# A change to a kernel

A Trainium2 kernel in raw Bass. Each change is traced through the code before it is run; then its result is given, and at the end why.

## The inputs

From the reference program:

~~~python
kernel_name = 'mk_gnn_resnorm_d2_gnn_r32_96ece6'
~~~

The reference program's inputs, by name, type and shape:

~~~text
x: float32 [3125, 256]
src: int32 [50000]
dst: int32 [50000]
edge_type_64: int32 [50000]
edge_weight: float32 [50000]
L0_gnn_W1: float32 [4, 256, 256]
L0_gnn_b1: float32 [4, 256]
L0_gnn_W2: float32 [4, 256, 64]
L0_gnn_b2: float32 [4, 64]
L0_gnn_attn_w: float32 [4, 129, 1]
L0_gnn_attn_b: float32 [4, 1]
L1_gnn_query_emb: float32 [256]
L1_gnn_Wq: float32 [256, 256]
L1_gnn_bq: float32 [256]
L1_gnn_Wk: float32 [256, 256]
L1_gnn_bk: float32 [256]
L1_gnn_Wv: float32 [256, 256]
L1_gnn_bv: float32 [256]
L1_gnn_rel_w: float32 [64, 64]
L1_gnn_Wo: float32 [256, 256]
L1_gnn_bo: float32 [256]
L1_gnn_gamma: float32 [256]
L1_gnn_beta: float32 [256]
~~~

## The kernel

This version passes the check below. Parts that the changes do not touch are left out, as marked.

~~~python
from contextlib import ExitStack
import concourse.bass as bass
from concourse import mybir
ALU = mybir.AluOpType
ACT = mybir.ActivationFunctionType
AX = mybir.AxisListType
F32 = mybir.dt.float32
BF16 = mybir.dt.bfloat16
I32 = mybir.dt.int32
U32 = mybir.dt.uint32
I16 = mybir.dt.int16
P = 128
N, E = 3125, 50000
D, HEADS, HD, RELS = 256, 4, 64, 64
HID = 256
NW = -(-N // P)
# ... lines 17 to 21 left out
TPG = 2
GE = TPG * P
NG = (E + NW * (GE - 1)) // GE
NT = NG * TPG
SL = 4
# ... lines 27 to 29 left out
SCRAP = TRASH + P
ROWW = 264
VROW = 260
FH = HD + 2
# ... lines 34 to 45 left out
def allocators(nc, ctx, stage):
    numbers = []
    def sb(name, shape, dt):
        return ctx.enter_context(nc.sbuf_tensor(f"{stage}_{name}", shape, dt))
    def psum(name, shape):
        return ctx.enter_context(nc.psum_tensor(f"{stage}_{name}", shape, F32))
# ... lines 52 to 55 left out
    def sems(names):
        return named(**{n: sem(n) for n in names.split()})
    def slot_sems(names):
        return [[sem(f"{n}_{b}") for b in range(SL)] for n in names.split()]
# ... lines 60 to 63 left out
    return sb, psum, sems, slot_sems
def prepare(nc, i, t):
    with ExitStack() as ctx:
        sb, psum, sems, slot_sems = allocators(nc, ctx, "prepare")
# ... lines 68 to 113 left out
        ps_f = [psum(f"ps_f{b}", [P, 512]) for b in range(2)]
        ps_c = psum("ps_c", [P, 512])
        s = sems("pad_set const_set ident_set tri_set x_in w_in e_in prep w2x_set x_turned xt_copied hid_made "
                       "hid_kept f_made f_copied f_hi f_res f_mid f_lo x_staged d counted totals")
        with nc.Block() as block:
            @block.sync
            def _(sp):
# ... lines 121 to 135 left out
                for dst_tile, src in ((src_i, i.src), (dst_i, i.dst), (typ_i, i.edge_type_64), (wgt, i.edge_weight)):
                    sp.dma_start(dst_tile[0:P - 1, :], src[0:(P - 1) * EPP].rearrange("(p j) -> p j", p=P - 1)).then_inc(s.e_in, 16)
                    sp.dma_start(dst_tile[P - 1:P, 0:TAIL_EDGES], src[(P - 1) * EPP:E].rearrange("(a j) -> a j", a=1)).then_inc(s.e_in, 16)
            @block.gpsimd
            def _(pool):
# ... lines 141 to 174 left out
                def split_rest(c):
                    for w in range(CW):
# ... lines 177 to 180 left out
                        nc.gpsimd.tensor_tensor(fres[:, b, :], ftmp[:, b, :], hi, ALU.subtract).then_inc(s.f_res, 1)
                        pool.wait_ge(s.f_mid, n + 1)
                        nc.gpsimd.tensor_tensor(lo, fres[:, b, :], mid, ALU.subtract).then_inc(s.f_lo, 1)
                def turn(c):
                    pool.wait_ge(s.x_turned, (c + 1) * CW)
                    pool.tensor_copy(x_now[:, :, :], t.x[:, bass.ds(c * CW + CW, CW), :]).then_inc(s.x_staged, 1)
                    split_rest(c)
# ... lines 188 to 239 left out
            def _(act):
                act.wait_ge(s.w_in, 16 * 7)
                def turn(c):
                    for w in range(CW):
                        act.wait_ge(s.x_turned, c * CW + w + 1)
                        nc.scalar.activation(x_t[:, :, w * P:(w + 1) * P], ps_x[w % 2][:, 0:2 * P].rearrange("p (k n) -> p k n", k=2),
                                             ACT.Copy).then_inc(s.xt_copied, 1)
# ... lines 247 to 253 left out
                    for w in range(CW):
# ... lines 255 to 263 left out
                        nc.scalar.activation(ftmp[:, b, :], ps_f[b][:, 0:HEADS * FH], ACT.Copy).then_inc(s.f_copied, 1)
                        nc.scalar.activation(hi, ps_f[b][:, 0:HEADS * FH], ACT.Copy).then_inc(s.f_hi, 1)
                        act.wait_ge(s.f_res, n + 1)
                        nc.scalar.activation(mid, fres[:, b, :], ACT.Copy).then_inc(s.f_mid, 1)
                rounds(act, CH, turn)
            @block.vector
            def _(dve):
# ... lines 271 to 283 left out
                nc.vector.tensor_copy(w2x[:, :, :, 0:HD], w2[:, :, :, :]).then_inc(s.prep, 1)
                nc.vector.tensor_copy(w2x[:, :, :, HD:FH], dots[:, :, 0:2, :]).then_inc(s.prep, 1)
                nc.vector.tensor_copy(b2x[:, :, 0:HD], b2[:, :, :]).then_inc(s.prep, 1)
                step_done(nc.vector.tensor_copy(b2x[:, :, HD:HD + 1], dots[:, :, 2, 0:1]))
                nc.vector.tensor_copy(t.elem_w[:, :], aw[:, :, 2 * HD]).then_inc(s.prep, 1)
                nc.vector.tensor_tensor(b2x[:, :, HD + 1], dots[:, :, 2, 1], ab[:, :], ALU.add).then_inc(s.prep, 1)
                dve.wait_ge(s.prep, 5)
                dve.sem_inc(s.w2x_set, 1)
# ... lines 292 to 301 left out
                with dve.Fori(0, NW) as k:
                    row = mask[:, bass.ds(k, 1), :].rearrange("p a j -> p (a j)")
                    nc.vector.tensor_scalar(row, t.rec[:, :, 0], win_end[:, bass.ds(k, 1)], None, ALU.is_lt).then_inc(s.d, 1)
                done[0] += NW
                dve.wait_ge(s.d, done[0])
                step_done(nc.vector.tensor_reduce(cnt[:, NW:2 * NW], mask[:, :, :], AX.X, ALU.add))
                before = done[0]
                with dve.Fori(0, NW) as k:
                    row = mask[:, bass.ds(k, 1), :].rearrange("p a j -> p (a j)")
                    rnk = rank[:, bass.ds(k, 1), :].rearrange("p a j -> p (a j)")
                    nc.vector.tensor_scalar(row, t.rec[:, :, 3], win_no[:, bass.ds(k, 1)], None, ALU.is_equal).then_inc(s.d, 1)
                    dve.wait_ge(s.d, 2 * k + before + 1)
                    nc.vector.tensor_tensor_scan(rnk, ones_e[:, :], row, 0.0, ALU.mult, ALU.add).then_inc(s.d, 1)
# ... lines 315 to 322 left out
                step_done(nc.vector.tensor_tensor(tot[:, NW:2 * NW], off[:, 1:NW + 1], off[:, 0:NW], ALU.subtract))
                step_done(nc.vector.tensor_scalar(gi[:, :, :].rearrange("p a k -> p (a k)"), tot[:, :], float(GE - 1), None, ALU.add))
# ... lines 325 to 328 left out
                step_done(nc.vector.tensor_tensor(fst[:, :, :], cum[:, :, :], grp[:, :, :], ALU.subtract))
                step_done(nc.vector.tensor_scalar(base[:, :], fst[:, 0, :], float(GE), -1.0, ALU.mult, ALU.add))
# ... lines 331 to 333 left out
                step_done(nc.vector.tensor_scalar(no_fill[:, 0, :], grp[:, 0, :], 0.0, None, ALU.is_equal))
                step_done(nc.vector.tensor_scalar(no_fill[:, 1, :], fill[:, 1, :], float(NG), None, ALU.is_ge))
                step_done(nc.vector.tensor_scalar(fill[:, :, :], fill[:, :, :], float(GE), None, ALU.mult))
                step_done(nc.vector.tensor_tensor(scrap[:, :, :], scrap[:, :, :], fill[:, :, :], ALU.subtract))
# ... lines 338 to 341 left out
                with dve.Fori(0, NW) as k:
                    row = mask[:, bass.ds(k, 1), :].rearrange("p a j -> p (a j)")
                    rnk = rank[:, bass.ds(k, 1), :].rearrange("p a j -> p (a j)")
                    nc.vector.scalar_tensor_tensor(rnk, rnk, base[:, bass.ds(k, 1)], row, ALU.add, ALU.mult).then_inc(s.d, 1)
                done[0] += NW
                dve.wait_ge(s.d, done[0])
                step_done(nc.vector.tensor_reduce(t.rec[:, :, 5], rank[:, :, :].rearrange("p k j -> p j k"), AX.X, ALU.add))
                def windows_passed(a):
                    step_done(nc.vector.tensor_tensor(reach[:, :, :], g_no[:, :].unsqueeze(2).broadcast_to([P, NG, NW]),
                                                      cum[:, a, :].unsqueeze(1).broadcast_to([P, NG, NW]), ALU.is_ge))
                    step_done(nc.vector.tensor_reduce(acc_f[:, a, :], reach[:, :, :], AX.X, ALU.add))
                    step_done(nc.vector.tensor_scalar(acc_f[:, a, :], acc_f[:, a, :], float(NW - 1), None, ALU.min))
                windows_passed(0)
                step_done(nc.vector.tensor_copy(t.src_win[:, :], acc_f[:, 0, :]))
                windows_passed(1)
                step_done(nc.vector.tensor_copy(t.dst_win[:, :], acc_f[:, 1, :]))
                step_done(nc.vector.tensor_scalar(t.win_base[:, :], acc_f[:, 1, :], float(P), None, ALU.mult))
                step_done(nc.vector.tensor_scalar(t.win_lane[:, :], t.win_base[:, :], t.lane[:, 0:1], None, ALU.add))
                step_done(nc.vector.scalar_tensor_tensor(off[:, 0:NW], fst[:, 1, :], -float(GE), off[:, 0:NW], ALU.mult, ALU.add))
                step_done(nc.vector.tensor_tensor(step[:, 0:NW - 1], off[:, 1:NW], off[:, 0:NW - 1], ALU.subtract))
                step_done(nc.vector.memset(step[:, NW - 1:NW], float(2 * E)))
                step_done(nc.vector.tensor_tensor(reach_o[:, :, :], reach[:, :, :], step[:, :].unsqueeze(1).broadcast_to([P, NG, NW]), ALU.mult))
                step_done(nc.vector.tensor_reduce(acc_f[:, 2, :], reach_o[:, :, :], AX.X, ALU.add))
                step_done(nc.vector.scalar_tensor_tensor(acc_f[:, 3, :], g_no[:, :], float(GE), acc_f[:, 2, :], ALU.mult, ALU.add))
                step_done(nc.vector.tensor_scalar(t.first_edge[:, :], acc_f[:, 3, :], float(E), None, ALU.min))
def edge_tables(nc, i, t):
    with ExitStack() as ctx:
        sb, psum, sems, slot_sems = allocators(nc, ctx, "edge_tables")
        neutral = sb("neutral", [P, TPG, ROWW], F32)
        pad_rec = sb("pad_rec", [P, TPG, 8], F32)
        pad_row = sb("pad_row", [3, GE], I16)
        s = sems("neutral_set written")
        with nc.Block() as block:
            @block.gpsimd
            def _(pool):
                pool.memset(neutral[:, :, 0:D], 0.0).then_inc(s.neutral_set, 1)
                pool.memset(neutral[:, :, D:D + HEADS], -BIG).then_inc(s.neutral_set, 1)
                pool.memset(neutral[:, :, D + HEADS:ROWW], -1.0).then_inc(s.neutral_set, 1)
                pool.memset(pad_rec[:, :, :], float(NO_NODE)).then_inc(s.neutral_set, 1)
                pool.memset(pad_row[:, :], NO_NODE).then_inc(s.neutral_set, 1)
            @block.sync
            def _(sp):
                sp.dma_start(t.rec_dram[0:EPAD, :].rearrange("(p j) c -> p (j c)", p=P),
                             t.rec[:, :, :].rearrange("p j c -> p (j c)")).then_inc(s.written, 16)
                for r in range(3):
                    sp.dma_start(t.row_dram[r, 0:EPAD].rearrange("(p j) -> p j", p=P), t.row16[:, r, :]).then_inc(s.written, 16)
                sp.wait_ge(s.neutral_set, 5)
                sp.dma_start(t.rec_dram[EPAD:EPAD + GE, :].rearrange("(q p) c -> p q c", p=P), pad_rec[:, :, :]).then_inc(s.written, 16)
                sp.dma_start(t.row_dram[:, EPAD:EPAD + GE], pad_row[:, :]).then_inc(s.written, 16)
                with sp.Fori(0, 2 * NW) as k:
                    at = sp.value_load(t.fill_at[0:1, bass.ds(k, 1)], min_val=0, max_val=SCRAP + (2 * NW - 1) * GE)
                    sp.dma_start(t.rows_dram[bass.ds(at, GE), :].rearrange("(q p) c -> p q c", p=P), neutral[:, :, :]).then_inc(s.written, 16)
                sp.wait_ge(s.written, 16 * (6 + 2 * NW))
# ... lines 395 to 415 stand in the diff
                def turn(r):
                    for b in range(SL):
                        g = SL * r + b
# ... lines 419 to 424 stand in the diff
                rounds(sp, NG // SL, turn)
# ... lines 426 to 480 stand in the diff
                body(NG // SL - 1, True)
            @block.tensor
            def _(pe):
                def turn(r):
# ... lines 485 to 512 stand in the diff
                                                        ACT.Copy)
                        last.then_inc(f_copied[b], 1)
                rounds(act, NG // SL, turn)
            @block.gpsimd
            def _(pool):
# ... lines 518 to 524 stand in the diff
                                                    row[:, b, q, :], None, bounds_check=NROWS - 1,
                                                    oob_is_err=False).then_inc(row_out[b], 16)
                rounds(pool, NG // SL, turn)
                for b in range(SL):
                    pool.wait_ge(row_out[b], 16 * TPG * (NG // SL))
def layer0_sum(nc, i, t):
    with ExitStack() as ctx:
        sb, psum, sems, slot_sems = allocators(nc, ctx, "layer0_sum")
        hide = sb("hide", [P, NT], F32)
        masked = sb("masked", [P, NT, HEADS], F32)
        top_lane = sb("top_lane", [P, HEADS], F32)
        top = sb("top", [P, HEADS], F32)
        rin = sb("rin", [P, SL, TPG, ROWW], F32)
        rel = sb("rel", [P, SL, TPG, HEADS], F32)
        hot = sb("hot", [P, SL, TPG, P], F32)
        rhs = sb("rhs", [P, SL, TPG, D + HEADS], F32)
        ps = [psum(f"ps{b}", [P, 512]) for b in range(SL)]
        s = sems("d lane_top top_set acc_zero")
        rows_in, hot_made, weighed, summed, kept = slot_sems("rows_in hot_made weighed summed kept")
        scaled_dve, scaled_pool = slot_sems("scaled_dve scaled_pool")
        def scale(eng, b, q, sem):
            return eng.tensor_tensor(rhs[:, b, q, 0:D].rearrange("p (h f) -> p h f", h=HEADS),
                                     rin[:, b, q, 0:D].rearrange("p (h f) -> p h f", h=HEADS),
                                     rhs[:, b, q, D:D + HEADS].unsqueeze(2).broadcast_to([P, HEADS, HD]), ALU.mult).then_inc(sem, 1)
        with nc.Block() as block:
            @block.sync
            def _(sp):
                def turn(r):
                    for b in range(SL):
                        sp.wait_ge(hot_made[b], r)
                        sp.wait_ge(scaled_dve[b], r)
                        sp.wait_ge(scaled_pool[b], r)
                        sp.dma_start(rin[:, b, :, :], t.rows_dram[bass.ds((SL * r + b) * GE, GE), :]
                                     .rearrange("(q p) c -> p q c", p=P)).then_inc(rows_in[b], 16)
                rounds(sp, NG // SL, turn)
            @block.gpsimd
            def _(pool):
                pool.memset(t.acc[:, :, :], 0.0).then_inc(s.acc_zero, 1)
                pool.wait_ge(s.lane_top, 1)
                pool.partition_all_reduce(top[:, :], top_lane[:, :], P, bass.bass_isa.ReduceOp.max).then_inc(s.top_set, 1)
                def turn(r):
                    for b in range(SL):
                        pool.wait_ge(weighed[b], r + 1)
                        pool.wait_ge(summed[b], r)
                        scale(nc.gpsimd, b, 1, scaled_pool[b])
                rounds(pool, NG // SL, turn)
            @block.scalar
            def _(act):
                def turn(r):
                    for b in range(SL):
                        act.wait_ge(hot_made[b], r + 1)
                        act.wait_ge(summed[b], r)
                        nc.scalar.activation(rhs[:, b, :, D:D + HEADS], rel[:, b, :, :], ACT.Exp).then_inc(weighed[b], 1)
                rounds(act, NG // SL, turn)
            @block.tensor
            def _(pe):
                def turn(r):
                    for b in range(SL):
                        pe.wait_ge(scaled_dve[b], r + 1)
                        pe.wait_ge(scaled_pool[b], r + 1)
                        pe.wait_ge(kept[b], r)
                        for q in range(TPG):
                            last = nc.tensor.matmul(ps[b][:, 0:D + HEADS], hot[:, b, q, :], rhs[:, b, q, :],
                                                    start=q == 0, stop=q == TPG - 1)
                        last.then_inc(summed[b], 1)
                rounds(pe, NG // SL, turn)
            @block.vector
            def _(dve):
                nc.vector.tensor_scalar(hide[:, :], t.valid[:, :], 1.0, BIG, ALU.subtract, ALU.mult).then_inc(s.d, 1)
                dve.wait_ge(s.d, 1)
                nc.vector.tensor_tensor(masked[:, :, :], t.score[:, :, :], hide[:, :].unsqueeze(2).broadcast_to([P, NT, HEADS]),
                                        ALU.add).then_inc(s.d, 1)
                dve.wait_ge(s.d, 2)
                nc.vector.tensor_reduce(top_lane[:, :], masked[:, :, :].rearrange("p n h -> p h n"), AX.X, ALU.max).then_inc(s.lane_top, 1)
                dve.wait_ge(s.top_set, 1)
                dve.wait_ge(s.acc_zero, 1)
                def prepare_group(r, b):
                    dve.wait_ge(rows_in[b], 16 * (r + 1))
                    dve.wait_ge(summed[b], r)
                    dve.wait_ge(weighed[b], r)
                    for q in range(TPG):
                        nc.vector.tensor_scalar(hot[:, b, q, :], t.cols[:, :], rin[:, b, q, D + HEADS:D + HEADS + 1], None, ALU.is_equal)
                    nc.vector.tensor_tensor(rel[:, b, :, :], rin[:, b, :, D:D + HEADS],
                                            top[:, :].unsqueeze(1).broadcast_to([P, TPG, HEADS]), ALU.subtract).then_inc(hot_made[b], 1)
# ... lines 609 to 611 left out
                def add_group(r, b, g):
                    win = dve.value_load(t.src_win[0:1, bass.ds(g, 1)], min_val=0, max_val=NW - 1)
                    sums = t.acc[:, bass.ds(win, 1), 0:D + HEADS].rearrange("p a f -> p (a f)")
                    dve.wait_ge(summed[b], r + 1)
# ... lines 616 to 637 left out
def layer_norm_chunk(nc, dve, act_sem, d, n, v, mean, ssq, rstd):
    nc.vector.tensor_reduce(mean, v, AX.X, ALU.add).then_inc(d, 1)
# ... lines 640 to 642 left out
    nc.vector.tensor_tensor(v, v, mean.unsqueeze(2).broadcast_to([P, CW, D]), ALU.subtract).then_inc(act_sem, 1)
def layer0_nodes(nc, i, t):
    with ExitStack() as ctx:
        sb, psum, sems, slot_sems = allocators(nc, ctx, "layer0_nodes")
# ... lines 647 to 665 left out
        s = sems("w_in q_in pad_zero scaled d centred squared rooted normed enh_made turned enh_t_made projected "
                       "q_hi q_rest q_mid q_lo kv_kept k_out v_out")
        DSTEPS = 15
        with nc.Block() as block:
# ... lines 670 to 676 left out
                def turn(c):
                    sp.wait_ge(s.kv_kept, (c + 1) * CW)
                    sp.dma_start(t.key_dram[bass.ds(c * CW * P, CW * P), :].rearrange("(w p) m -> p w m", p=P), keys[:, :, :]).then_inc(s.k_out, 16)
                    sp.dma_start(t.val_dram[bass.ds(c * CW * P, CW * P), :].rearrange("(w p) m -> p w m", p=P),
                                 t.val[:, bass.ds(c * CW, CW), :]).then_inc(s.v_out, 16)
# ... lines 682 to 692 left out
            def _(dve):
                dve.wait_ge(s.pad_zero, 2)
                dve.wait_ge(s.scaled, 1)
                def project_rest(k, b):
                    dve.wait_ge(s.q_hi, k + 1)
                    nc.vector.tensor_tensor(qres[:, b, :], qtmp[:, b, :], t.table3[:, bass.ds(k, 1), 0:D].rearrange("p a m -> p (a m)"),
                                            ALU.subtract).then_inc(s.q_rest, 1)
                    dve.wait_ge(s.q_mid, k + 1)
                    nc.vector.tensor_tensor(t.table3[:, bass.ds(k, 1), 2 * ROWW:2 * ROWW + D].rearrange("p a m -> p (a m)"), qres[:, b, :],
                                            t.table3[:, bass.ds(k, 1), ROWW:ROWW + D].rearrange("p a m -> p (a m)"), ALU.subtract).then_inc(s.q_lo, 1)
                def turn(c):
# ... lines 704 to 706 left out
                    nc.vector.tensor_scalar(zero_w[:, :, :], weights, 0.0, None, ALU.is_equal).then_inc(s.d, 1)
                    dve.wait_ge(s.d, n + 1)
                    nc.vector.tensor_tensor(den[:, :, :], weights, zero_w[:, :, :], ALU.add).then_inc(s.d, 1)
                    nc.vector.tensor_reduce(mean[:, :], zero_w[:, :, :], AX.X, ALU.max).then_inc(s.d, 1)
# ... lines 711 to 713 left out
                    nc.vector.scalar_tensor_tensor(t.val[:, bass.ds(c * CW, CW), D], node_no[:, bass.ds(c * CW, CW)], float(N), mean[:, :],
                                                   ALU.is_lt, ALU.mult).then_inc(s.d, 1)
                    dve.wait_ge(s.d, n + 5)
                    for w in range(CW):
                        nc.vector.tensor_tensor(v[:, w, :].rearrange("p (h f) -> p h f", h=HEADS),
                                                t.acc[:, bass.ds(c * CW + w, 1), 0:D].rearrange("p a (h f) -> p (a h) f", h=HEADS),
                                                den[:, w, :].unsqueeze(2).broadcast_to([P, HEADS, HD]), ALU.mult).then_inc(s.d, 1)
# ... lines 721 to 729 left out
                    nc.vector.tensor_tensor(x, v[:, :, :], rstd[:, :].unsqueeze(2).broadcast_to([P, CW, D]), ALU.mult).then_inc(s.normed, 1)
                    dve.wait_ge(s.normed, c + 1)
                    dve.wait_ge(s.turned, c * CW)
                    nc.vector.tensor_tensor(enh[:, :, :], x, query[:, :].unsqueeze(1).broadcast_to([P, CW, D]), ALU.add).then_inc(s.enh_made, 1)
# ... lines 734 to 737 left out
            def _(act):
                def turn(c):
# ... lines 740 to 745 left out
                    for w in range(CW):
                        act.wait_ge(s.turned, c * CW + w + 1)
                        nc.scalar.activation(enh_t[:, :, w * P:(w + 1) * P], ps_x[w % 2][:, 0:2 * P].rearrange("p (k n) -> p k n", k=2),
                                             ACT.Copy).then_inc(s.enh_t_made, 1)
                    act.wait_ge(s.k_out, 16 * c)
                    for w in range(CW):
# ... lines 752 to 758 left out
                        nc.scalar.activation(t.table3[:, bass.ds(k, 1), 0:D].rearrange("p a m -> p (a m)"), ps_qk[b][:, 0:D], ACT.Copy).then_inc(s.q_hi, 1)
                        nc.scalar.activation(keys[:, w, :], ps_qk[b][:, D:2 * D], ACT.Copy)
                        nc.scalar.activation(t.val[:, bass.ds(k, 1), 0:D].rearrange("p a m -> p (a m)"), ps_v[b][:, 0:D], ACT.Copy).then_inc(s.kv_kept, 1)
                        act.wait_ge(s.q_rest, k + 1)
                        nc.scalar.activation(t.table3[:, bass.ds(k, 1), ROWW:ROWW + D].rearrange("p a m -> p (a m)"), qres[:, b, :], ACT.Copy).then_inc(s.q_mid, 1)
# ... lines 764 to 791 left out
def layer1_scores(nc, i, t):
    with ExitStack() as ctx:
        sb, psum, sems, slot_sems = allocators(nc, ctx, "layer1_scores")
# ... lines 795 to 798 left out
        hot = sb("hot", [P, SL, GE], BF16)
        hot_r = sb("hot_r", [RELS, SL, GE], BF16)
        at = sb("at", [P, SL, TPG], U32)
# ... lines 802 to 805 left out
        s = sems("rel_in d turn load_turn")
        wide_in, hot_made, q_ready, at_set, with_rel, multiplied, reduced = slot_sems("wide_in hot_made q_ready at_set with_rel multiplied reduced")
        key_in = t.key_in
        with nc.Block() as block:
            @block.sync
            def _(sp):
                sp.dma_start(rel[:, :], i.L1_gnn_rel_w).then_inc(s.rel_in, 16)
                def turn(r):
                    for b in range(SL):
                        e0 = sp.value_load(t.first_edge[0:1, bass.ds(SL * r + b, 1)], min_val=0, max_val=E)
                        sp.wait_ge(hot_made[b], r)
                        sp.sem_inc(s.load_turn, 1)
                        sp.dma_start(wide[:, b, :, :], t.row_dram[1:3, bass.ds(e0, GE)].partition_broadcast(P)).then_inc(wide_in[b], 16)
                rounds(sp, NG // SL, turn)
            @block.gpsimd
            def _(pool):
                def turn(r):
                    for b in range(SL):
                        pool.wait_ge(at_set[b], r + 1)
                        pool.wait_ge(multiplied[b], r)
                        pool.sem_inc(s.turn, 1)
                        for q in range(TPG):
                            pool.indirect_dma_start(key[:, b, q, :], None, t.key_dram,
                                                    bass.IndirectOffsetOnAxis(ap=at[:, b, q:q + 1], axis=0)).then_inc(key_in[b], 16)
                rounds(pool, NG // SL, turn)
            @block.tensor
            def _(pe):
                def turn(r):
                    for b in range(SL):
                        win = pe.value_load(t.dst_win[0:1, bass.ds(SL * r + b, 1)], min_val=0, max_val=NW - 1)
                        pe.wait_ge(hot_made[b], r + 1)
                        pe.wait_ge(multiplied[b], r)
                        for q in range(TPG):
                            for k in range(3):
                                nc.tensor.matmul(ps_q[b][:, q, :], hot[:, b, q * P:(q + 1) * P],
                                                 t.table3[:, bass.ds(win, 1), k * ROWW:k * ROWW + D].rearrange("p a m -> p (a m)"),
                                                 start=k == 0, stop=k == 2)
                        for q in range(TPG):
                            for k in range(3):
                                last = nc.tensor.matmul(ps_r[b][:, q * HD:(q + 1) * HD], hot_r[:, b, q * P:(q + 1) * P], rel3[:, k, :],
                                                        start=k == 0, stop=k == 2)
                        last.then_inc(q_ready[b], 1)
                rounds(pe, NG // SL, turn)
            @block.vector
            def _(dve):
# ... lines 851 to 859 left out
                def one_hots(r, b, g):
                    dve.wait_ge(wide_in[b], 16 * (r + 1))
                    dve.wait_ge(q_ready[b], r)
                    nc.vector.tensor_scalar(hot[:, b, :], wide[:, b, 0, :], t.win_lane[:, bass.ds(g, 1)], None, ALU.is_equal)
                    nc.vector.tensor_scalar(hot_r[:, b, :], wide[0:RELS, b, 1, :], t.lane[0:RELS, 0:1], None, ALU.is_equal).then_inc(hot_made[b], 1)
                def addresses(r, b, g):
                    dve.wait_ge(key_in[b], 16 * TPG * r)
                    nc.vector.tensor_scalar(at[:, b, :], t.edge[:, bass.ds(g * TPG, TPG), 1], float(NPAD - 1), None, ALU.min).then_inc(at_set[b], 1)
# ... lines 868 to 895 left out
            def _(act):
                def turn(r):
                    for b in range(SL):
                        g = SL * r + b
                        act.wait_ge(multiplied[b], r + 1)
                        for q in range(TPG):
                            for h in range(HEADS):
                                terms = prod[:, b, q, h * HD:(h + 1) * HD]
                                last = nc.scalar.activation(terms, terms, ACT.Copy,
                                                            accum_out=t.score[:, bass.ds(g * TPG + q, 1), h])
                        last.then_inc(reduced[b], 1)
                rounds(act, NG // SL, turn)
def segment_max(nc, i, t):
# ... lines 909 to 911 left out
    with ExitStack() as ctx:
        sb, psum, sems, slot_sems = allocators(nc, ctx, "segment_max")
# ... lines 914 to 931 left out
        s = sems("pads d laid turned kept edge_out tile_in carry_out carry_in max_made back added weights")
        BLOCKS4 = [(b, min(4, NB - b)) for b in range(0, NB, 4)]
        with nc.Block() as block:
            @block.gpsimd
            def _(pool):
                pool.memset(masked[:, NT:NTP, :], -BIG).then_inc(s.pads, 1)
                pool.memset(keys[:, NT:NTP, :], -1.0).then_inc(s.pads, 1)
# ... lines 939 to 959 left out
            def _(act):
                n = 0
                for to in (val, key):
                    for b0, m in BLOCKS4:
                        act.wait_ge(s.turned, n + 1)
                        nc.scalar.activation(to[:, b0:b0 + m, :], ps[n % 2][:, 0:m, :], ACT.Copy).then_inc(s.kept, 1)
                        n += 1
                flat = keys[:, :, :].rearrange("p n h -> p (n h)")
                for b0, m in BLOCKS4:
                    act.wait_ge(s.turned, n + 1)
                    nc.scalar.activation(flat[:, b0 * P:(b0 + m) * P], ps[n % 2][:, 0:m, :].rearrange("p a e -> p (a e)"), ACT.Copy).then_inc(s.kept, 1)
                    n += 1
                act.wait_ge(s.added, 1)
                nc.scalar.activation(t.score[:, :, :], t.score[:, :, :], ACT.Exp, scale=float(HD) ** -0.5).then_inc(s.weights, 1)
            @block.sync
            def _(sp):
                rows = t.edge_dram.rearrange("(b p c) -> p b c", p=P, c=4)
                tiles = t.edge_dram.rearrange("(n h c) -> h n c", h=HEADS, c=4)
# ... lines 978 to 982 left out
                sp.dma_start(by_tile[:, :, :], tiles).then_inc(s.tile_in, 16)
# ... lines 984 to 988 left out
            def _(dve):
# ... lines 990 to 1003 left out
                dve.sem_inc(s.laid, 1)
# ... lines 1005 to 1046 left out
                tt(t.score[:, :, :], masked[:, 0:NT, :], keys[:, 0:NT, :], ALU.subtract).then_inc(s.added, 1)
                dve.wait_ge(s.weights, 1)
                step_done(tt(t.score[:, :, :], t.score[:, :, :], t.valid[:, :].unsqueeze(2).broadcast_to([P, NT, HEADS]), ALU.mult))
def layer1_sum(nc, i, t):
    with ExitStack() as ctx:
        sb, psum, sems, slot_sems = allocators(nc, ctx, "layer1_sum")
        at = sb("at", [P, SL, TPG], U32)
        vin = sb("vin", [P, SL, TPG, VROW], F32)
        hot = sb("hot", [P, SL, TPG, P], F32)
        rhs = sb("rhs", [P, SL, TPG, D + HEADS + 1], F32)
        ps = [psum(f"ps{b}", [P, 512]) for b in range(SL)]
        s = sems("acc_zero turn")
        at_set, hot_made, weighed, scaled, summed, kept = slot_sems("at_set hot_made weighed scaled summed kept")
        val_in = t.val_in
        with nc.Block() as block:
            @block.gpsimd
            def _(pool):
                pool.memset(t.acc[:, :, :], 0.0).then_inc(s.acc_zero, 1)
                def turn(r):
                    for b in range(SL):
                        pool.wait_ge(at_set[b], r + 1)
                        pool.wait_ge(scaled[b], r)
                        pool.wait_ge(weighed[b], r)
                        pool.sem_inc(s.turn, 1)
                        for q in range(TPG):
                            pool.indirect_dma_start(vin[:, b, q, :], None, t.val_dram,
                                                    bass.IndirectOffsetOnAxis(ap=at[:, b, q:q + 1], axis=0)).then_inc(val_in[b], 16)
# ... lines 1074 to 1076 left out
                def turn(r):
                    for b in range(SL):
                        g = SL * r + b
                        act.wait_ge(val_in[b], 16 * TPG * (r + 1))
                        act.wait_ge(summed[b], r)
                        nc.scalar.activation(rhs[:, b, :, D:D + HEADS], t.score[:, bass.ds(g * TPG, TPG), :], ACT.Copy)
                        nc.scalar.activation(rhs[:, b, :, D + HEADS], vin[:, b, :, D], ACT.Copy).then_inc(weighed[b], 1)
# ... lines 1084 to 1086 left out
                def turn(r):
                    for b in range(SL):
                        pe.wait_ge(hot_made[b], r + 1)
                        pe.wait_ge(weighed[b], r + 1)
                        pe.wait_ge(scaled[b], r + 1)
                        pe.wait_ge(kept[b], r)
                        for q in range(TPG):
                            last = nc.tensor.matmul(ps[b][:, 0:D + HEADS + 1], hot[:, b, q, :], rhs[:, b, q, :],
                                                    start=q == 0, stop=q == TPG - 1)
                        last.then_inc(summed[b], 1)
                rounds(pe, NG // SL, turn)
            @block.vector
            def _(dve):
                dve.wait_ge(s.acc_zero, 1)
                def addresses(r, b, g):
                    dve.wait_ge(val_in[b], 16 * TPG * r)
                    nc.vector.tensor_scalar(at[:, b, :], t.edge[:, bass.ds(g * TPG, TPG), 1], float(NPAD - 1), None, ALU.min).then_inc(at_set[b], 1)
                def one_hots(r, b, g):
                    dve.wait_ge(summed[b], r)
                    for q in range(TPG):
                        last = nc.vector.tensor_scalar(hot[:, b, q, :], t.cols[:, :], t.local[:, bass.ds(g * TPG + q, 1)], None, ALU.is_equal)
                    last.then_inc(hot_made[b], 1)
# ... lines 1109 to 1117 left out
                def add_group(r, b, g):
                    win = dve.value_load(t.dst_win[0:1, bass.ds(g, 1)], min_val=0, max_val=NW - 1)
# ... lines 1120 to 1142 left out
def layer1_nodes(nc, i, t):
    with ExitStack() as ctx:
        sb, psum, sems, slot_sems = allocators(nc, ctx, "layer1_nodes")
# ... lines 1146 to 1170 left out
                def turn(c):
                    sp.wait_ge(s.normed, 3 * (c + 1))
                    sp.dma_start(i.out[bass.ds(c * CW * P, CW * P), :].rearrange("(w p) m -> p w m", p=P), v[:, :, :]).then_inc(s.out_done, 16)
# ... lines 1174 to 1182 left out
                def turn(c):
                    pe.wait_ge(s.msg_made, c + 1)
                    for w in range(CW):
                        if w < 2:
                            pe.wait_ge(s.msg_t_made, c * CW)
                        else:
                            pe.wait_ge(s.msg_t_made, c * CW + w - 1)
                        for half in range(2):
                            last = nc.tensor.transpose(ps_x[w % 2][:, half * P:(half + 1) * P], msg[:, w, half * P:(half + 1) * P], t.ident[:, :])
                        last.then_inc(s.turned, 1)
                    pe.wait_ge(s.msg_t_made, (c + 1) * CW)
                    for w in range(CW):
                        if w < 2:
                            pe.wait_ge(s.added, c * CW)
                        else:
                            pe.wait_ge(s.added, c * CW + w - 1)
                        for k in range(2):
                            nc.tensor.matmul(ps_o[w % 2][:, 0:D], msg_t[:, k, w * P:(w + 1) * P], wo[:, k, :], start=k == 0, stop=False)
                        nc.tensor.matmul(ps_o[w % 2][:, 0:D], t.ones[0:1, 0:P], bo[0:1, :], start=False, stop=True).then_inc(s.projected, 1)
# ... lines 1202 to 1204 left out
                def turn(c):
                    for w in range(CW):
                        act.wait_ge(s.turned, c * CW + w + 1)
                        nc.scalar.activation(msg_t[:, :, w * P:(w + 1) * P], ps_x[w % 2][:, 0:2 * P].rearrange("p (k n) -> p k n", k=2),
                                             ACT.Copy).then_inc(s.msg_t_made, 1)
                    for norm in range(2):
                        m = c * 2 + norm
                        act.wait_ge(s.centred, m + 1)
                        for w in range(CW):
                            nc.scalar.activation(sq[:, :], v[:, w, :], ACT.Square, accum_out=ssq[:, w:w + 1]).then_inc(s.squared, 1)
                            act.wait_ge(s.squared, m * CW + w + 1)
                        act.wait_ge(s.normed, 3 * c + norm + 1)
                        nc.scalar.activation(rstd[:, :], ssq[:, :], ACT.Sqrt).then_inc(s.rooted, 1)
# ... lines 1218 to 1268 left out
def build(nc, i):
    with ExitStack() as ctx:
        t = named()
        ring = lambda name: [ctx.enter_context(nc.semaphore(f"{name}_{b}")) for b in range(SL)]
        t.row_out, t.key_in, t.val_in = ring("row_out"), ring("key_in"), ring("val_in")
        sb = allocators(nc, ctx, "all")[0]
        t.x = sb("x", [P, NW, D], F32)
        t.table3 = sb("table3", [P, NW, 3 * ROWW], BF16)
        t.ident = sb("ident", [P, P], F32)
        t.lane = sb("lane", [P, 1], F32)
        t.trash = sb("trash", [P, 1], F32)
        t.cols = sb("cols", [P, P], F32)
        t.win_of_col = sb("win_of_col", [P, NW * HEADS], F32)
        t.ones = sb("ones", [P, P], F32)
        t.elem_w = sb("elem_w", [P, HEADS], F32)
# ... lines 1284 to 1286 left out
        t.first_edge = sb("first_edge", [P, NG], I32)
        t.win_base = sb("win_base", [P, NG], F32)
# ... lines 1289 to 1296 left out
        tiles = -(-NT // (P // HEADS)) * P
# ... lines 1298 to 1305 left out
        t.edge = sb("edge", [P, NT, 8], F32)
        t.local = sb("local", [P, NT], F32)
        t.valid = sb("valid", [P, NT], F32)
        t.score = sb("score", [P, NT, HEADS], F32)
# ... lines 1310 to 1335 left out
~~~

## The check

Each version is built for the chip and then run in the instruction-level simulator with its race detector on. The run must end, and the outputs must be finite and agree with the reference within bounds. A version can fail by a data race, a semaphore race, a deadlock, NaN or inf, wrong values, a read of memory that it has not written, or a refusal by the build. The simulator fills memory that was never written with NaN and refuses most reads of bytes that still belong to an earlier tile.

## Change 1, to the kernel above

~~~diff
--- before.py
+++ after.py
@@ -395,21 +395,21 @@
 def layer0_edges(nc, i, t):
     with ExitStack() as ctx:
         sb, psum, sems, slot_sems = allocators(nc, ctx, "layer0_edges")
+        TERMS = NW + 2
+        DST_TERM, WEIGHT_TERM = NW * HEADS, (NW + 1) * HEADS
         wide = sb("wide", [P, SL, 2, GE], I16)
         hot = sb("hot", [P, SL, 2, GE], BF16)
-        picked = sb("picked", [P, SL, TPG, NW * HEADS], F32)
-        part = sb("part", [P, SL, TPG, HEADS], F32)
-        dst_part = sb("dst_part", [P, SL, TPG, HEADS], F32)
+        terms = sb("terms", [P, SL, TPG, TERMS * HEADS], F32)
+        weighted = sb("weighted", [P, NT, HEADS], F32)
         row = sb("row", [P, SL, TPG, ROWW], F32)
         at = sb("at", [P, SL, TPG], U32)
-        at_f = sb("at_f", [P, SL, TPG], F32)
+        at_f = sb("at_f", [P, NT], F32)
         ps_f = [psum(f"ps_f{b}", [P, TPG, 512]) for b in range(2)]
         ps_a = [psum(f"ps_a{b}", [P, TPG, 256]) for b in range(2)]
-        s = sems("d turn load_turn row_zero")
-        wide_in, rec_in, hot_made, f_ready = slot_sems("wide_in rec_in hot_made f_ready")
-        scored, f_copied = slot_sems("scored f_copied")
+        s = sems("d turn load_turn row_zero recorded")
+        rec_in, wide_in, hot_made, a_ready, f_ready = slot_sems("rec_in wide_in hot_made a_ready f_ready")
+        picked, terms_in, at_set, summed, f_copied = slot_sems("picked terms_in at_set summed f_copied")
         row_out = t.row_out
-        dst_part_copied, = slot_sems("dst_part_copied")
         with nc.Block() as block:
             @block.sync
             def _(sp):
@@ -419,6 +419,8 @@
                         e0 = sp.value_load(t.first_edge[0:1, bass.ds(g, 1)], min_val=0, max_val=E)
                         sp.dma_start(t.edge[:, bass.ds(g * TPG, TPG), :],
                                      t.rec_dram[bass.ds(e0, GE), :].rearrange("(q p) c -> p q c", p=P)).then_inc(rec_in[b], 16)
+                    for b in range(SL):
+                        e0 = sp.value_load(t.first_edge[0:1, bass.ds(SL * r + b, 1)], min_val=0, max_val=E)
                         sp.wait_ge(hot_made[b], r)
                         sp.sem_inc(s.load_turn, 1)
                         sp.dma_start(wide[:, b, :, :], t.row_dram[0:2, bass.ds(e0, GE)].partition_broadcast(P)).then_inc(wide_in[b], 16)
@@ -426,55 +428,66 @@
             @block.vector
             def _(dve):
                 nc.vector.memset(row[:, :, :, D + HEADS:ROWW], 0.0).then_inc(s.row_zero, 1)
-                dve.wait_ge(s.row_zero, 1)
                 def one_hots(r, b, g):
                     dve.wait_ge(wide_in[b], 16 * (r + 1))
                     dve.wait_ge(f_ready[b], r)
                     nc.vector.tensor_scalar(hot[:, b, 0, :], wide[:, b, 0, :], t.lane[:, 0:1], None, ALU.is_equal)
                     nc.vector.tensor_scalar(hot[:, b, 1, :], wide[:, b, 1, :], t.win_lane[:, bass.ds(g, 1)], None,
                                             ALU.is_equal).then_inc(hot_made[b], 1)
-                STEPS = 12
-                def scores(r, b, g):
-                    e = t.edge[:, bass.ds(g * TPG, TPG), :]
-                    n = g * STEPS
-                    dve.wait_ge(rec_in[b], 16 * (r + 1))
-                    nc.vector.tensor_scalar(t.local[:, bass.ds(g * TPG, TPG)], e[:, :, 0], t.win_base[:, bass.ds(g, 1)], None,
-                                            ALU.subtract).then_inc(s.d, 1)
-                    nc.vector.tensor_scalar(t.valid[:, bass.ds(g * TPG, TPG)], e[:, :, 0], t.win_base[:, bass.ds(g, 1)], float(P),
-                                            ALU.subtract, ALU.is_lt).then_inc(s.d, 1)
-                    dve.wait_ge(f_ready[b], r + 1)
-                    for q in range(TPG):
-                        nc.vector.scalar_tensor_tensor(picked[:, b, q, :], t.win_of_col[:, :], e[:, q, 3:4],
-                                                       ps_a[b % 2][:, q, 0:NW * HEADS], ALU.is_equal, ALU.mult).then_inc(s.d, 1)
+                STEPS = 4
+                def records(r):
+                    n = r * STEPS
+                    tiles = bass.ds(r * SL * TPG, SL * TPG)
+                    groups = bass.ds(r * SL, SL)
+                    dst = t.edge[:, tiles, 0].rearrange("p (g q) -> p g q", q=TPG)
+                    for b in range(SL):
+                        dve.wait_ge(rec_in[b], 16 * (r + 1))
+                    nc.vector.tensor_tensor(t.local[:, tiles].rearrange("p (g q) -> p g q", q=TPG), dst,
+                                            t.win_base[:, groups].unsqueeze(2).broadcast_to([P, SL, TPG]), ALU.subtract).then_inc(s.d, 1)
+                    nc.vector.tensor_tensor(weighted[:, tiles, :], t.edge[:, tiles, 4:5].broadcast_to([P, SL * TPG, HEADS]),
+                                            t.elem_w[:, :].unsqueeze(1).broadcast_to([P, SL * TPG, HEADS]), ALU.mult).then_inc(s.d, 1)
                     dve.wait_ge(s.d, n + 2)
-                    nc.vector.scalar_tensor_tensor(at_f[:, b, :], e[:, :, 5], t.trash[:, 0:1], t.valid[:, bass.ds(g * TPG, TPG)],
+                    nc.vector.tensor_scalar(t.valid[:, tiles], t.local[:, tiles], float(P), None, ALU.is_lt).then_inc(s.d, 1)
+                    dve.wait_ge(s.d, n + 3)
+                    nc.vector.scalar_tensor_tensor(at_f[:, tiles], t.edge[:, tiles, 5], t.trash[:, 0:1], t.valid[:, tiles],
                                                    ALU.subtract, ALU.mult).then_inc(s.d, 1)
                     dve.wait_ge(s.d, n + 4)
-                    nc.vector.tensor_reduce(part[:, b, :, :], picked[:, b, :, :].rearrange("p q (w h) -> p q h w", h=HEADS),
-                                            AX.X, ALU.add).then_inc(s.d, 1)
+                    dve.sem_inc(s.recorded, 1)
+                def pick(r, b, g):
+                    dve.wait_ge(a_ready[b], r + 1)
+                    dve.wait_ge(summed[b], r)
+                    for q in range(TPG):
+                        nc.vector.scalar_tensor_tensor(terms[:, b, q, 0:NW * HEADS], t.win_of_col[:, :],
+                                                       t.edge[:, bass.ds(g * TPG + q, 1), 3:4].rearrange("p a c -> p (a c)"),
+                                                       ps_a[b % 2][:, q, 0:NW * HEADS], ALU.is_equal, ALU.mult).then_inc(picked[b], 1)
+                def addresses(r, b, g):
                     dve.wait_ge(row_out[b], 16 * TPG * r)
-                    dve.wait_ge(s.d, n + 5)
-                    nc.vector.tensor_scalar(at[:, b, :], at_f[:, b, :], t.trash[:, 0:1], None, ALU.add).then_inc(s.d, 1)
-                    nc.vector.tensor_copy(row[:, b, :, D + HEADS:D + HEADS + 1], e[:, :, 2:3]).then_inc(s.d, 1)
-                    dve.wait_ge(s.d, n + 6)
-                    for q in range(TPG):
-                        nc.vector.scalar_tensor_tensor(part[:, b, q, :], t.elem_w[:, :], e[:, q, 4:5],
-                                                       part[:, b, q, :], ALU.mult, ALU.add).then_inc(s.d, 1)
-                    dve.wait_ge(dst_part_copied[b], r + 1)
-                    dve.wait_ge(s.d, n + 10)
-                    nc.vector.tensor_tensor(t.score[:, bass.ds(g * TPG, TPG), :], part[:, b, :, :],
-                                            dst_part[:, b, :, :], ALU.add).then_inc(s.d, 1)
-                    nc.vector.tensor_tensor(row[:, b, :, D:D + HEADS], part[:, b, :, :], dst_part[:, b, :, :], ALU.add).then_inc(s.d, 1)
-                    dve.wait_ge(s.d, n + 12)
-                    dve.sem_inc(scored[b], 1)
+                    nc.vector.tensor_scalar(at[:, b, :], at_f[:, bass.ds(g * TPG, TPG)], t.trash[:, 0:1], None, ALU.add).then_inc(at_set[b], 1)
+                def sum_terms(r, b):
+                    dve.wait_ge(picked[b], TPG * (r + 1))
+                    dve.wait_ge(terms_in[b], 2 * (r + 1))
+                    nc.vector.tensor_reduce(row[:, b, :, D:D + HEADS], terms[:, b, :, :].rearrange("p q (w h) -> p q h w", h=HEADS),
+                                            AX.X, ALU.add).then_inc(summed[b], 1)
+                def keep_scores(r):
+                    dve.wait_ge(summed[SL - 1], r + 1)
+                    nc.vector.tensor_scalar(t.score[:, bass.ds(r * SL * TPG, SL * TPG), :],
+                                            row[:, :, :, D:D + HEADS].rearrange("p g q h -> p (g q) h"), 0.0, None, ALU.add)
                 def body(r, last):
                     for b in range(SL):
-                        if b < SL - 1:
-                            one_hots(r, b + 1, SL * r + b + 1)
+                        pick(r, b, SL * r + b)
+                        if b < SL - 2:
+                            one_hots(r, b + 2, SL * r + b + 2)
                         elif not last:
-                            one_hots(r + 1, 0, SL * r + SL)
-                        scores(r, b, SL * r + b)
+                            one_hots(r + 1, b + 2 - SL, SL * r + b + 2)
+                        addresses(r, b, SL * r + b)
+                        if b == 1 and not last:
+                            records(r + 1)
+                        sum_terms(r, b)
+                    keep_scores(r)
                 one_hots(0, 0, 0)
+                one_hots(0, 1, 1)
+                records(0)
+                dve.wait_ge(s.row_zero, 1)
                 body(0, False)
                 with dve.Fori(1, NG // SL - 1) as r:
                     body(r, False)
@@ -485,28 +498,35 @@
                     for b in range(SL):
                         win = pe.value_load(t.dst_win[0:1, bass.ds(SL * r + b, 1)], min_val=0, max_val=NW - 1)
                         pe.wait_ge(hot_made[b], r + 1)
-                        pe.wait_ge(f_copied[(b + 2) % SL], r + b // 2)
-                        pe.wait_ge(scored[(b + 2) % SL], r + b // 2)
-                        for q in range(TPG):
-                            for k in range(3):
-                                feats = t.table3[:, bass.ds(win, 1), k * ROWW:k * ROWW + HEADS * FH].rearrange("p a f -> p (a f)")
-                                nc.tensor.matmul(ps_f[b % 2][:, q, 0:HEADS * FH], hot[:, b, 1, q * P:(q + 1) * P], feats,
-                                                 start=k == 0, stop=k == 2)
+                        pe.wait_ge(picked[(b + 2) % SL], TPG * (r + b // 2))
                         for q in range(TPG):
                             for k in range(3):
                                 last = nc.tensor.matmul(ps_a[b % 2][:, q, 0:NW * HEADS], hot[:, b, 0, q * P:(q + 1) * P],
                                                         t.table3[:, :, k * ROWW + HD:k * ROWW + HEADS * FH:FH],
                                                         start=k == 0, stop=k == 2)
+                        last.then_inc(a_ready[b], 1)
+                        pe.wait_ge(f_copied[(b + 2) % SL], r + b // 2)
+                        for q in range(TPG):
+                            for k in range(3):
+                                feats = t.table3[:, bass.ds(win, 1), k * ROWW:k * ROWW + HEADS * FH].rearrange("p a f -> p (a f)")
+                                last = nc.tensor.matmul(ps_f[b % 2][:, q, 0:HEADS * FH], hot[:, b, 1, q * P:(q + 1) * P], feats,
+                                                        start=k == 0, stop=k == 2)
                         last.then_inc(f_ready[b], 1)
                 rounds(pe, NG // SL, turn)
             @block.scalar
             def _(act):
-                def turn(r):
-                    for b in range(SL):
+                act.wait_ge(s.row_zero, 1)
+                def turn(r):
+                    act.wait_ge(s.recorded, r + 1)
+                    for b in range(SL):
+                        tiles = bass.ds((SL * r + b) * TPG, TPG)
+                        act.wait_ge(summed[b], r)
+                        nc.scalar.activation(terms[:, b, :, WEIGHT_TERM:WEIGHT_TERM + HEADS], weighted[:, tiles, :], ACT.Copy).then_inc(terms_in[b], 1)
+                        act.wait_ge(row_out[b], 16 * TPG * r)
+                        nc.scalar.activation(row[:, b, :, D + HEADS], t.edge[:, tiles, 2], ACT.Copy)
                         act.wait_ge(f_ready[b], r + 1)
-                        act.wait_ge(scored[b], r)
-                        nc.scalar.activation(dst_part[:, b, :, :], ps_f[b % 2][:, :, HD + 1:HEADS * FH:FH], ACT.Copy).then_inc(dst_part_copied[b], 1)
-                        act.wait_ge(row_out[b], 16 * TPG * r)
+                        nc.scalar.activation(terms[:, b, :, DST_TERM:DST_TERM + HEADS], ps_f[b % 2][:, :, HD + 1:HEADS * FH:FH],
+                                             ACT.Copy).then_inc(terms_in[b], 1)
                         for q in range(TPG):
                             last = nc.scalar.activation(row[:, b, q, 0:D].rearrange("p (h f) -> p h f", h=HEADS),
                                                         ps_f[b % 2][:, q, 0:HEADS * FH].rearrange("p (h f) -> p h f", h=HEADS)[:, :, 0:HD],
@@ -518,7 +538,8 @@
                 def turn(r):
                     for b in range(SL):
                         pool.wait_ge(f_copied[b], r + 1)
-                        pool.wait_ge(scored[b], r + 1)
+                        pool.wait_ge(at_set[b], r + 1)
+                        pool.wait_ge(summed[b], r + 1)
                         pool.sem_inc(s.turn, 1)
                         for q in range(TPG):
                             pool.indirect_dma_start(t.rows_dram, bass.IndirectOffsetOnAxis(ap=at[:, b, q:q + 1], axis=0),
~~~

### Trace

1. Hunks in diff order.
 - Declarations: `picked`, `part` and `dst_part` become `terms` [P,4,2,108] and `weighted` [P,440,4]; `at_f` grows to [P,440]. Semaphores `recorded`, `a_ready`, `picked`, `terms_in`, `at_set` and `summed` arrive; `scored` and `dst_part_copied` go.
 - SP: all four record loads of a turn now precede its four wide loads.
 - DVE: `scores` splits into `records`, `pick`, `addresses`, `sum_terms` and `keep_scores`; one-hots run two groups ahead.
 - PE: `ps_a` first with its own semaphore, then `ps_f`.
 - ACT: copies the weight term, `row` column 260 and the destination term.
 - Pool: waits on `at_set` and `summed` instead of `scored`.

2. Sizes. NW=25, NG=(50000+25·255)//256=220, NT=440, 55 turns. TERMS=27; picked columns are 0..99, `DST_TERM`=100, `WEIGHT_TERM`=104, ending at 108. The reduction over "(w h) -> h w" covers 27 written terms per head. Every column is written each trip: 0..99 by `pick`, the other two ranges by ACT. No unwritten column is summed.

3. Space. The new stage holds wide 4096 + hot 4096 + terms 3456 + weighted 7040 + row 8448 + at 32 + at_f 1760 = 28928 bytes per partition. `layer0_sum` already holds hide 1760 + masked 7040 + top 32 + rin 8448 + rel 128 + hot 4096 + rhs 8320 = 29824 beside the `all` tensors. The stage contexts close before the next opens, so the new stage is below one that fits. PSUM is unchanged: 4 banks of `ps_f`, 2 of `ps_a`. The stage has 45 semaphores, of the 256 on the core, of which some are reserved.

4. Do record loads share a semaphore in flight? SP turn 0 waits `hot_made[b]` at 0, so turn 1's loads issue beside turn 0's on `rec_in[b]`, while `records(0)` waits for 16. The Trainium skill warns that two DMAs in flight on one semaphore can mix their engine completions. In the old order the turn-1 load for slot 0 likewise followed waits of 0 only. For turn 2, both versions need `hot_made[3]>=1`; old `one_hots(0,3)` preceded the wait for `rec_in[0]>=32`, and new `one_hots(0,3)` precedes `records(1)`. Depth is two in each version, from the same queue, and that pattern got through the detector before. The change adds no deeper overlap; a little doubt remains.

5. `records(r)` counts. Four increments of `s.d` per turn, n=4r. local and weighted lead to n+2; valid, reading local, to n+3; at_f, reading valid, to n+4; then `dve.sem_inc(s.recorded, 1)`. Turn 0: 2,3,4; turn 1: 6,7,8; turn 54: 218,219,220. No other DVE line increments `s.d`. `valid` as `local < 128` equals the old fused subtract and compare. The broadcast and split views keep at most two free dimensions. Values agree.

6. Is `t.edge` ordered for ACT's column 2 and for `pick`? DVE waits all four `rec_in` before `recorded`, and ACT waits `s.recorded, r + 1`. `pick` follows `records` on DVE. Each trip has its own tiles of `t.edge`, `weighted` and `at_f`, so nothing is rewritten under a reader. Closed.

7. `ps_a`. PE slot b=0, turn r waits `picked[2]>=2r`; b=2 waits `picked[0]>=2(r+1)`. These are the picks of the previous user of the bank b%2. DVE reads only after `a_ready[b]>=r+1`, carried by the last of six matmuls. The q=1 group's start clears the bank's bits only after q=0's group is complete, as the skill's accumulation rule requires. `ps_f` is now read only by ACT, whose `f_copied[b]` follows the destination copy in its FIFO; PE waits for it. No bank is read by two engines.

8. `terms` reuse. `pick` waits `summed[b]>=r`, and ACT's first write waits the same. ACT's second write follows in its queue. `sum_terms` waits `picked[b]>=2(r+1)` and `terms_in[b]>=2(r+1)`: turn 0: 2 and 2, turn 54: 110 and 110. Each semaphore has one incrementing engine.

9. `row` reuse. DVE waits `row_out[b]>=32r` in `addresses` before `sum_terms` writes 256..259. ACT waits the same before columns 260 and 0..255. Pool waits `f_copied`, `at_set` and `summed`, which cover every writer; the zero pad is covered because both DVE and ACT waited `row_zero`. Column 260 has no increment of its own, but the later ACT copy carries `f_copied`, and the skill gives ACT a strict FIFO.

10. `keep_scores` reads four slots after waiting only `summed[3]>=r+1`. Slots 0..2 were reduced earlier on the same FIFO engine, so the last completion covers them. Its write of `t.score` carries no increment. Does the last trip leak into `layer0_sum`? The reader there is DVE, behind `dve.wait_ge(s.d, 1)` on a later DVE instruction, which cannot finish before the older write. The next trip's `sum_terms` overwrite comes after many DVE instructions whose semaphores were waited. The merged view "(g q)" has strides 528 and 264, which join evenly.

11. One-hots two ahead. Prologue makes (0,0) and (0,1); body makes b+2, then (r+1,0) at b=2 and (r+1,1) at b=3. The last body skips b>=2 and `records`. `hot[b]` waits `f_ready[b]>=r`, now the last PE read of both halves. All 220 groups are made once.

12. Deadlock. Body r, b=0: `pick` needs PE `ps_a`(r,0), which needs `hot_made[0]` from body r-1 and `picked[2]=2r`, both past. PE's preceding `ps_f`(r-1,3) needs `f_copied[1]>=r`, so ACT (r-1,1) needs `recorded>=r`, made in body r-2. `sum_terms(r,0)` needs ACT (r,0): `recorded>=r+1` from body r-1, `summed[0]>=r`, `row_out[0]>=32r`, all earlier work. At b=1, `records(r+1)` needs SP's turn r+1 loads, behind wide(r,3), which needs only `hot_made[3]>=r`, past. Turn 0 passes with zeros. No cycle appears.

13. Operands. ACT reads PSUM and SBUF, writes fp32 SBUF; `pick` has one PSUM tensor input and a [P,1] scalar; Pool touches no PSUM. All are legal.

14. Forecast. The riskiest new access is the uncounted `t.score` write, closed by DVE's FIFO and the wait in `layer0_sum`. The shared `rec_in` overlap is of the old depth. The version is expected to pass.

Verdict before the run: it passes the check (chance of passing: 83 in 100).

### Result

The version failed with a semaphore race.

~~~text
SemaphoreRace: SP (I-1350) increments semaphore 142:layer0_edges_rec_in_0 from 32 to 48 and is not ordered after DVE (I-1542)'s wait for it >= 32, which can be met by SP (I-1350) (incremented it to 32) and also by this update: on hardware the wait may pass after either.
~~~

## Trying a fix

The message sets SP's record load for slot 0 of turn 2, which takes `rec_in[0]` from 32 to 48, against DVE's wait for 32 in `records(1)`. Turn 2's four record loads now start the turn. The last wait before them is turn 1's `sp.wait_ge(hot_made[3], 1)`, met by `one_hots(0, 3)`. DVE makes that one-hot in `body(0)` at b=1, before `records(1)`, so the load can add before the wait passes. Nor does it wait for the increment to 32. Step 4 saw this order and excused it by depth. The hoisted loop leaves all four slots so. The repair tried here puts turn r's loads behind the waits of `records(r - 1)`. `s.recorded` already reports those, so one wait before the loop covers every slot.

~~~diff
--- before.py
+++ after.py
@@ -415,4 +415,5 @@
             def _(sp):
                 def turn(r):
+                    sp.wait_ge(s.recorded, r)
                     for b in range(SL):
                         g = SL * r + b
~~~

Turn r's loads now follow `recorded` reaching r, which DVE adds after all four waits for 16r, so each slot has one record load in flight. Turn 0 waits for 0. Turn 1 needs `records(0)`, fed by turn 0 alone; later turns need `records(r - 1)` in `body(r - 2)`, which needs no load of turn r. No cycle appears. The remaining risk is a second fault elsewhere in the split stage that this message hid. Chance of passing: 88 in 100.

The patched version passed the check.

The run confirms that one wait on `s.recorded` removes the report and that no second fault was hidden behind it in the simulator; the patched version was not run on a chip. The patch cures the fault: each slot has at most one record load in flight. It gives up the overlap of two turns' record loads, and keeps the hoisted loop and the split stages. The argument takes `rounds`, whose lines are left out, to run SP's turns in order and to add no wait of its own.

## Why change 1 failed

A wait for at least a count is safe if the next increment is ordered after that wait, or after the increments it counted. Before the change, `one_hots(1, 0)` waited on the wide load queued behind that record load before `scores(1, 0)`, which likely satisfied the detector. On a chip, the Trainium skill's DMA page warns, two DMAs in flight on one semaphore can pass the wait early, leaving stale `t.edge` bytes.

The trace in hindsight. Step 4 went wrong. It had the right semaphore, the right turn and the skill's warning, and then closed on "that pattern got through the detector before" and "The change adds no deeper overlap".

Equal depth was taken for equal protection. The step did not ask what DVE had already waited for when it reached the record wait. In the removed code, `one_hots(r + 1, 0, SL * r + SL)` preceded the `scores` of turn r+1. In the new body, `records(r + 1)` stands at b=1, while the first one-hot of that turn comes at b=2.

The first trip shows the contrast: `one_hots(0, 0, 0)` waits for a wide load issued after all four record loads, and it precedes `records(0)`. That the report starts at the second trip agrees with this reading but does not prove it.

The question to ask needs no detector history: which wait holds the next load back until the count before it has been reached or consumed, or, if none does, which earlier wait of the consumer already shows that count reached? The patched version has one. Step 6 closed the order of `t.edge` on the same `rec_in` waits, so it fell with step 4. Step 14 carried the same error into the forecast.

To carry over. When a change moves a wait on a DMA semaphore in the consumer, or a load on that semaphore in the producer, check that the next load on that semaphore is issued only after that wait or after the increments it counts, and list the earlier waits, on later DMAs of the same queue, from which the detector may have taken the count as reached; on a chip, place in one queue is no substitute for a wait on the full count.
